# Rebalancing the expert block gather between the DMA queue and GpSimd, and reordering the TensorE attention steps

A Trainium2 kernel in raw Bass, reviewed for correctness before it was run.

## The reference

~~~python
import numpy as np
import jax
import jax.numpy as jnp
def _softmax(x, axis=-1):
    return jax.nn.softmax(x, axis=axis)
def _gelu(x):
    return jax.nn.gelu(x, approximate=True)
def _silu(x):
    return jax.nn.silu(x)
def _sigmoid(x):
    return jax.nn.sigmoid(x)
def _layernorm(x, axis=-1, eps=1e-05):
    m = jnp.mean(x, axis=axis, keepdims=True)
    v = jnp.var(x, axis=axis, keepdims=True)
    return (x - m) / jnp.sqrt(v + eps)
def _scatter_add(tgt, idx, src, axis=0):
    return tgt.at[idx].add(src)
def _segment_sum(src, seg, n):
    return jax.ops.segment_sum(src, seg, n)
kernel_name = 'mk_xattn_ffn_d1_seqx_r8_ffca9c'
def setup_inputs(seed: int=0):
    np.random.seed(seed)
    _w = jnp.asarray
    def _rec_inputs():
        import jax
        import jax.numpy as jnp
        _rk = jax.random.key(seed)
        x = -0.0002928 + 1 * jax.random.normal(jax.random.fold_in(_rk, 1), (128, 64, 128), jnp.float32)
        _lenS = 64 - jax.random.randint(jax.random.fold_in(_rk, 7), (128,), 0, max(1, 64 // 4) + 1, jnp.int32)
        _lenS2 = 64 - jax.random.randint(jax.random.fold_in(_rk, 8), (128,), 0, max(1, 64 // 4) + 1, jnp.int32)
        _ctx_1024P = jax.random.normal(jax.random.fold_in(_rk, 11), (128, 16, 128), jnp.float32)
        _ctx_1024c = jax.random.dirichlet(jax.random.fold_in(_rk, 511), 0.3 * jnp.ones((16,), jnp.float32), (128, 64))
        _ctx_1024t = jnp.einsum('bsk,bkd->bsd', _ctx_1024c, _ctx_1024P)
        _ctx_1024t = _ctx_1024t * jax.lax.rsqrt(jnp.mean(jnp.square(_ctx_1024t)) + 1e-12) * 0.953939
        ctx_1024 = -1.39393e-06 + 0.999914 * (_ctx_1024t + 0.3 * jax.random.normal(jax.random.fold_in(_rk, 611), (128, 64, 128), jnp.float32))
        return (x, ctx_1024)
    x, ctx_1024 = _rec_inputs()
    def _L0_xattn_setup():
        import jax, jax.numpy as jnp
        import numpy as np
        B, S, D, H = (2, 256, 128, 16)
        HD = D // H
        SCALE = HD ** (-0.5)
        NEG = -1000000000.0
        key = jax.random.key(seed)
        ks = jax.random.split(key, 7)
        w_std = 1.0 / np.sqrt(D)
        return {'query': jax.random.normal(ks[0], (B, S, D), dtype=jnp.float32), 'key': jax.random.normal(ks[1], (B, S, D), dtype=jnp.float32), 'value': jax.random.normal(ks[2], (B, S, D), dtype=jnp.float32), 'Wq': jax.random.normal(ks[3], (D, D), dtype=jnp.float32) * w_std, 'Wk': jax.random.normal(ks[4], (D, D), dtype=jnp.float32) * w_std, 'Wv': jax.random.normal(ks[5], (D, D), dtype=jnp.float32) * w_std, 'Wo': jax.random.normal(ks[6], (D, D), dtype=jnp.float32) * w_std}
    _L0_xattn_all = _L0_xattn_setup()
    _L0_xattn_in = {k: v for k, v in _L0_xattn_all.items() if k in ('Wq', 'Wk', 'Wv', 'Wo')}
    del _L0_xattn_all
    def _L0_ffn_setup():
        import jax, jax.numpy as jnp
        import numpy as np
        B, S, D, F, E, TOP_K = (4, 256, 128, 512, 8, 2)
        LN_EPS = 1e-05
        key = jax.random.key(seed)
        ks = jax.random.split(key, 4)
        sc = lambda fan_in: 1.0 / np.sqrt(fan_in)
        return {'x': jax.random.normal(ks[0], (B, S, D), jnp.float32), 'W1': jax.random.normal(ks[1], (E, D, F), jnp.float32) * sc(D), 'b1': jnp.zeros((E, F), jnp.float32), 'W2': jax.random.normal(ks[2], (E, F, D), jnp.float32) * sc(F), 'b2': jnp.zeros((E, D), jnp.float32), 'Wr': jax.random.normal(ks[3], (D, E), jnp.float32) * sc(D), 'br': jnp.zeros((E,), jnp.float32), 'gamma': jnp.ones((D,), jnp.float32), 'beta': jnp.zeros((D,), jnp.float32)}
    _L0_ffn_all = _L0_ffn_setup()
    _L0_ffn_in = {k: v for k, v in _L0_ffn_all.items() if k in ('W1', 'b1', 'W2', 'b2', 'Wr', 'br', 'gamma', 'beta')}
    del _L0_ffn_all
    return {'x': x, 'ctx_1024': ctx_1024, 'L0_xattn_Wq': _L0_xattn_in['Wq'], 'L0_xattn_Wk': _L0_xattn_in['Wk'], 'L0_xattn_Wv': _L0_xattn_in['Wv'], 'L0_xattn_Wo': _L0_xattn_in['Wo'], 'L0_ffn_W1': _L0_ffn_in['W1'], 'L0_ffn_b1': _L0_ffn_in['b1'], 'L0_ffn_W2': _L0_ffn_in['W2'], 'L0_ffn_b2': _L0_ffn_in['b2'], 'L0_ffn_Wr': _L0_ffn_in['Wr'], 'L0_ffn_br': _L0_ffn_in['br'], 'L0_ffn_gamma': _L0_ffn_in['gamma'], 'L0_ffn_beta': _L0_ffn_in['beta']}
def reference(x, ctx_1024, L0_xattn_Wq, L0_xattn_Wk, L0_xattn_Wv, L0_xattn_Wo, L0_ffn_W1, L0_ffn_b1, L0_ffn_W2, L0_ffn_b2, L0_ffn_Wr, L0_ffn_br, L0_ffn_gamma, L0_ffn_beta):
    import jax
    import jax.numpy as jnp
    def _L0_xattn_ref(query, key, value, Wq, Wk, Wv, Wo):
        import jax, jax.numpy as jnp
        import numpy as np
        B, S, D, H = (2, 256, 128, 16)
        HD = D // H
        SCALE = HD ** (-0.5)
        NEG = -1000000000.0
        b, sq, d = query.shape
        sk = key.shape[1]
        q = (query @ Wq.T).reshape(b, sq, H, HD).transpose(0, 2, 1, 3)
        k = (key @ Wk.T).reshape(b, sk, H, HD).transpose(0, 2, 1, 3)
        v = (value @ Wv.T).reshape(b, sk, H, HD).transpose(0, 2, 1, 3)
        scores = jnp.einsum('bhqd,bhkd->bhqk', q, k) * SCALE
        causal = jnp.arange(sq)[:, None] >= jnp.arange(sk)[None, :]
        scores = jnp.where(causal[None, None], scores, NEG)
        attn = jax.nn.softmax(scores, axis=-1)
        out = jnp.einsum('bhqk,bhkd->bhqd', attn, v)
        out = out.transpose(0, 2, 1, 3).reshape(b, sq, d)
        return out @ Wo.T
    def _L0_ffn_ref(x, W1, b1, W2, b2, Wr, br, gamma, beta):
        import jax, jax.numpy as jnp
        import numpy as np
        B, S, D, F, E, TOP_K = (4, 256, 128, 512, 8, 2)
        LN_EPS = 1e-05
        b, s, d = x.shape
        e = Wr.shape[1]
        rw = jax.nn.softmax(x.mean(axis=1) @ Wr + br, axis=-1)
        x_flat = x.reshape(-1, d)
        rw_tok = jnp.repeat(rw, s, axis=0)
        tk_w, tk_i = jax.lax.top_k(rw_tok, TOP_K)
        tk_w = jax.nn.softmax(tk_w, axis=-1)
        h = jax.nn.gelu(jnp.einsum('nd,edf->enf', x_flat, W1) + b1[:, None, :], approximate=False)
        expert_out = jnp.einsum('enf,efd->end', h, W2) + b2[:, None, :]
        onehot = jax.nn.one_hot(tk_i, e, dtype=x.dtype)
        cw = jnp.einsum('nk,nke->ne', tk_w, onehot)
        out = jnp.einsum('ne,end->nd', cw, expert_out).reshape(b, s, d)
        y = out + x
        mu = y.mean(axis=-1, keepdims=True)
        var = y.var(axis=-1, keepdims=True)
        return (y - mu) / jnp.sqrt(var + LN_EPS) * gamma + beta
    x = x + _L0_xattn_ref(_layernorm(x, axis=-1), ctx_1024, ctx_1024, L0_xattn_Wq, L0_xattn_Wk, L0_xattn_Wv, L0_xattn_Wo)
    x = x + _L0_ffn_ref(_layernorm(x, axis=-1), L0_ffn_W1, L0_ffn_b1, L0_ffn_W2, L0_ffn_b2, L0_ffn_Wr, L0_ffn_br, L0_ffn_gamma, L0_ffn_beta)
    return x
_drawn_inputs = setup_inputs
def setup_inputs(seed=0):
    import zlib
    import numpy as np
    out = dict(_drawn_inputs(seed))
    spreads = {'L0_ffn_b1': (0.0, 0.372),
     'L0_ffn_b2': (0.0, 0.273),
     'L0_ffn_br': (0.0, 0.1),
     'L0_ffn_gamma': (1.0, 0.2),
     'L0_ffn_beta': (0.0, 0.1)}
    factors = {}
    for name, (base, spread) in spreads.items():
        noise = np.random.default_rng([zlib.crc32(name.encode()), seed]).standard_normal(out[name].shape)
        drawn = base * np.exp(spread * noise) if base else spread * noise
        out[name] = jnp.asarray(drawn.astype(out[name].dtype))
    for name, factor in factors.items():
        out[name] = (out[name] * factor).astype(out[name].dtype)
    return out
~~~

## The kernel before

This version passed the check below.

Parts that the change does not touch are left out, as marked.

~~~python
from contextlib import ExitStack
import numpy as np
import concourse.bass as bass
from concourse import mybir
F32 = mybir.dt.float32
F32R = mybir.dt.float32r
BF16 = mybir.dt.bfloat16
I32 = mybir.dt.int32
ALU = mybir.AluOpType
ACT = mybir.ActivationFunctionType
AX = mybir.AxisListType
NB, S, D = 128, 64, 128
H, HD = 16, 8
E, F = 8, 512
FC = F // 128
SCALE = HD ** -0.5
EPS = 1e-5
MASKED = -1e30
NT = NB // 2
NP = NT // 2
GB = 8
HALF = GB // 2 * S
MAXBLK = (2 * NB + (GB - 1) * E) // GB
SLOTS = (MAXBLK + 1) * GB
NOBATCH = NB
def ge(eng, sem, n):
    if isinstance(n, int) and n <= 0:
        return
    eng.wait_ge(sem, n)
LOGIT, EXPW, PROB, TIE, CAND, PICK1, REST, PICK2, CWR, SEL, POS, SLOT = range(12)
def settle(eng, sem):
    eng.wait_ge(sem, 1)
def build(nc, x, ctxT, wq, wk, wv, wo, w1, b1, w2, b2, wr, br, gamma, beta, out):
    es = ExitStack()
    with es:
        def sb(name, shape, dt=F32):
            return es.enter_context(nc.sbuf_tensor(name, shape, dt))
        def sem(name):
            return es.enter_context(nc.semaphore(name))
        X = sb("x_res", [128, NT, D])
        ZT = sb("zT", [128, (NB + GB) * S])
        YT = sb("yT", [128, (NB + GB) * S])
        W1R = sb("w1_raw", [128, 2, F])
        W2R = sb("w2_raw", [128, 2, F])
        B1A = sb("b1_all", [128, E + 1, FC])
        B2A = sb("b2_all", [128, D])
        WR = sb("wr", [128, E])
        BR = sb("br", [128, E])
        GAM = sb("gamma_bc", [128, D])
        BET = sb("beta_bc", [128, D])
        WQ = sb("wq", [128, D])
        WK = sb("wk", [128, D])
        WV = sb("wv", [128, 2, D // 2])
        WO = sb("wo", [128, D])
        WOZ = sb("wo_half", [128, 2, D])
# ... lines 56 to 69 left out
        IOT = sb("iota_int", [128, SLOTS], I32)
        bcol = sb("batch_minus_filler", [128, 2])
        CT = sb("ctxT_pair", [128, 2, 256])
        XN = sb("xn", [128, 2, D])
        XK = sb("xnT_and_kT", [128, 512])
        QR = sb("q_by_row_group", [128, 2, 4, 4, S])
        KM = sb("k_by_head", [128, 2, 4, 4, S])
        VM = sb("v_blocks", [128, 2, 4, 8, 2, HD])
        SS = sb("scores_shifted", [128, 2, 512])
        PP = sb("probs", [128, 4, 512])
        PT = sb("probsT", [128, 2, 512])
        AT = sb("attnT", [128, 2, 2, 128])
        MX = sb("row_max", [128, 2, 8])
        SM = sb("row_sum", [128, 2, 8])
        RC = sb("row_sum_recip", [128, 2, 8])
# ... lines 85 to 92 left out
        ZZ = sb("z_pair", [128, 2, D])
        ZS = sb("z_sums", [128, NB])
        RL = sb("router", [128, 12, E])
        RV = sb("router_cols", [128, 17])
        CWT = sb("combine_T", [E, 128 + 24])
        NE1 = sb("expert_counts", [E, 4])
        NEI = sb("expert_counts_int", [E, 2], I32)
        NEB = sb("expert_blocks_bc", [E, 128])
        STI = sb("block_starts_int", [128, E + 1], I32)
        IDX = sb("slot_batch_int", [1, SLOTS], I32)
        OH = PP[:, 2:4, 0:SLOTS]
        OHF = PP[:, 1, 0:SLOTS]
        CW = sb("slot_weight", [128, SLOTS])
        XR = PP[:, 0:1, :].rearrange("p a (h t) -> p (a h) t", h=2)
        XGH = sb("gather_hi", [128, 2, HALF], F32R)
        XGL = sb("gather_lo", [128, 2, HALF], F32R)
# ... lines 109 to 113 left out
        G = QR[:, :, :, :, :].rearrange("p a b c d -> p (a b c d)").rearrange("p (h c t) -> p h c t", h=2, c=FC)
        GH = sb("gelu_hi", [128, 2, FC, HALF], F32R)
        GL = sb("gelu_lo", [128, 2, FC, HALF], F32R)
# ... lines 117 to 120 left out
        CWX = [SS[:, 0, :], SS[:, 1, :], PT[:, 0, :], PT[:, 1, :]]
        YN = KM[:, :, :, :, :].rearrange("p a b c d -> p (a b c d)").rearrange("p (k m d) -> p k m d", k=4, m=4)
        bank = [es.enter_context(nc.psum_tensor(f"bank{n}", [128, 512], F32)) for n in range(8)]
# ... lines 124 to 143 left out
        p_r, v_r, a_r, v_rt, a_yt = sem("p_route"), sem("v_route"), sem("a_route"), sem("v_top_two"), sem("a_yT")
        d_xr = [sem("d_gather_half0"), sem("d_gather_half1")]
        g_xr = sem("g_gather_last")
        a_hi, g_lo = sem("a_gather_hi"), sem("g_gather_lo")
        a_whi, g_w0, v_w, v_b1 = (sem("a_weights_hi"), sem("g_weights_0_split"), sem("v_weights_split"),
# ... lines 149 to 154 left out
        p_y, v_bn3, v_mv3, g_eps3, g_rs3, v_nb3 = (sem("p_y"), sem("v_bn3"), sem("v_mv3"), sem("g_eps3"),
                                                   sem("g_rstd3"), sem("v_shift3"))
        v_bn3p, v_mv3p, a_ynp = sem("v_bn3_part"), sem("v_mv3_part"), sem("a_y_normed_part")
        v_gam, v_outp = sem("v_gamma"), sem("v_out_part")
        a_cw = sem("a_token_weights")
        a_yn, g_gam, v_out = sem("a_y_normed"), sem("g_gamma"), sem("v_out")
        block = es.enter_context(nc.Block())
        def load_values(engine, cells, least, most, unchecked=None):
            return nc.values_load_multi_w_load_instructions(cells, engines=(engine,), min_val=least, max_val=most,
                                                            skip_runtime_bounds_check_because=unchecked)[1]
        def expert_bounds(engine, e2):
            return load_values(engine, STI[0:1, bass.ds(2 * e2, 3)], 0, MAXBLK)
        def half_batches(engine, g, half):
            return load_values(engine, IDX[0:1, bass.ds(8 * g + 4 * half, 4)], 0, NB + GB - 1,
                               "a batch or filler by the one-hots")
        def hidden_bank(half, c):
            return bank[c if half == 0 else (4, 5, 0, 1)[c]]
        @block.sync
        def _(sp):
            def load_expert(w1e, w2e, par):
                sp.dma_start(W1R[:, par, :], w1e).then_inc(d_ex[par], 16)
                sp.dma_start(W2R[:, par, :].rearrange("p (c d) -> p c d", d=D),
                             w2e.rearrange("(c p) d -> p c d", p=128)).then_inc(d_ex[par], 16)
            def gather(g):
                for half in range(2):
                    b = half_batches(mybir.EngineType.SP, g, half)
                    sp.wait_ge(g_lo, 2 * g + (half + 1))
                    for k in range(3):
                        sp.dma_start(XR[:, half, S * k:S * k + S],
                                     ZT[:, bass.ds(b[k] * S, S)]).then_inc(d_xr[half], 16)
            def gather_experts(e2, more):
                bounds = expert_bounds(mybir.EngineType.SP, e2)
                for par in range(2):
                    with sp.Fori(bounds[par], bounds[par + 1]) as g:
                        gather(g)
                    if not more and par == 0:
                        sp.wait_ge(v_w, E - 1)
                        load_expert(w1[0], w2[0], 0)
                    elif more:
                        settle(sp, v_setup)
                        sp.wait_ge(v_w, 2 * e2 + (par + 1))
                        load_expert(w1[bass.ds(2 * e2 + (par + 2), 1)].rearrange("o p f -> (o p) f"),
                                    w2[bass.ds(2 * e2 + (par + 2), 1)].rearrange("o f d -> (o f) d"), par)
                return bounds[2]
            xv = x.rearrange("(t p) d -> p t d", p=128)
            sp.dma_start(X[:, 0:4, :], xv[:, 0:4, :]).then_inc(d_x, 16)
            for w_sb, w_dram in ((WQ[:, :], wq), (WK[:, :], wk), (WV[:, :, :], wv), (WO[:, :], wo)):
                sp.dma_start(w_sb, w_dram).then_inc(d_w, 16)
            for p in range(2):
                sp.dma_start(CT[:, p, :], ctxT[:, 256 * p:256 * p + 256]).then_inc(d_ct[p], 16)
            for w_sb, w_dram in ((B1A[:, 0:E, :], b1), (WR[:, :], wr),
                                 (BR[:, :], br.partition_broadcast(128)),
                                 (GAM[:, :], gamma.partition_broadcast(128)),
                                 (BET[:, :], beta.partition_broadcast(128))):
                sp.dma_start(w_sb, w_dram).then_inc(d_late, 16)
# ... lines 210 to 213 left out
            with sp.Fori(1, NP // 2 - 1) as i:
                sp.wait_ge(d_x, 16 * i + 16)
                sp.dma_start(X[:, bass.ds(i * 4 + 4, 4), :], xv[:, bass.ds(i * 4 + 4, 4), :]).then_inc(d_x, 16)
                for par in range(2):
                    sp.wait_ge(p_v, 2 * i + (par - 1))
                    sp.dma_start(CT[:, par, :], ctxT[:, bass.ds(i * 512 + par * 256, 256)]).then_inc(d_ct[par], 16)
            for par in range(2):
                sp.wait_ge(p_v, NP - 3 + par)
# ... lines 222 to 233 left out
            with sp.Fori(0, 4) as o:
                for k in range(4):
                    sp.wait_ge(v_out, o * 4 + (k + 1))
                    sp.dma_start(ov[:, bass.ds(o * 16 + 4 * k, 4), :], YN[:, k, :, :]).then_inc(d_out[k], 16)
            for k in range(4):
                sp.wait_ge(d_out[k], 80)
        @block.tensor
        def _(pe):
            def prep_xk(P, par):
# ... lines 243 to 246 left out
                nc.tensor.matmul(J0[:, 256:512], WK[:, :], CT[:, par, :], start=True, stop=True).then_inc(p_xk, 1)
            def prep_q(P):
                ge(pe, a_xk, P + 1)
                nc.tensor.matmul(J0[:, 0:256], WQ[:, :], XK[:, 0:256], start=True, stop=True).then_inc(p_q, 1)
# ... lines 251 to 272 left out
            def turn(i, k):
                U = 8 * i + k
# ... lines 275 to 279 left out
                mm.then_inc(p_t, 1)
            def attend(i, k):
                U, P, T, s, par = 8 * i + k, 2 * i + k // 4, 4 * i + k // 2, k % 4, k // 4 % 2
                if s == 0:
# ... lines 284 to 292 left out
            def project(T, t, z_before, v_before):
                ge(pe, a_at, T + 1)
                ge(pe, v_x2, T)
                ge(pe, a_zt, z_before)
                ge(pe, a_v, v_before)
                for b in range(2):
                    for r2 in range(2):
                        mm = nc.tensor.matmul(J1[64 * b:64 * b + 64, 0:D], AT[:, t, b, 64 * r2:64 * r2 + 64],
                                              WOZ[:, r2, :], start=(r2 == 0), stop=(r2 == 1))
                mm.then_inc(p_w, 1)
            def turn_z(P, x2_before):
                ge(pe, a_z, P + 1)
                ge(pe, v_x2, x2_before)
                if isinstance(P, int):
                    ge(pe, a_zt, P)
                for k in range(2):
                    mm = nc.tensor.transpose(J1[:, 128 * k:128 * k + 128], ZZ[:, k, :], ident[:, :])
                mm.then_inc(p_zt, 1)
            def steps(i):
                static = isinstance(i, int)
                for u in range(8):
                    P, U, s, h = 2 * i + u // 4, 8 * i + u, u % 4, u // 4
                    more = not static or P + 1 < NP
                    if not static or U < NB:
                        scores(i, u)
                    if not static or 0 <= U - 3 < NB:
                        turn(i, u - 3)
                    if s == 0 and more:
                        pe.wait_ge(d_ct[(h + 1) % 2], 16 * i + 16 * (h + 1))
                        prep_xk(P + 1, (h + 1) % 2)
                    if not static or 0 <= U - 4 < NB:
                        attend(i, u - 4)
                    if s == 1 and more:
                        prep_q(P + 1)
                    if s == 0 and (not static or 0 <= P - 2 < NP):
                        project(4 * i + (2 * h - 3), 1, P - 3, P + 1 if not static else min(P + 1, NP))
                    if s == 1 and (not static or 0 <= P - 3 < NP):
                        turn_z(P - 3, 4 * i + 2 * h - 2 if not static else min(2 * P - 2, NT))
                    if s == 2 and (not static or 0 <= P - 1 < NP):
                        project(4 * i + (2 * h - 2), 0, P - 2, P + 1 if not static else min(P + 1, NP))
                    if s == 3 and more:
                        prep_v(P + 1, (h + 1) % 2, 4 * i + 2 * h - 1)
            pe.wait_ge(g_const, 1)
            pe.wait_ge(d_w, 64)
            pe.wait_ge(d_ct[0], 16)
            prep_xk(0, 0)
            prep_q(0)
            prep_v(0, 0, 0)
            pe.wait_ge(g_const, 3)
            pe.wait_ge(v_setup, 4)
            steps(0)
            steps(1)
            with pe.Fori(2, NB // 8 - 1) as i:
                steps(i)
            steps(NB // 8 - 1)
            steps(NB // 8)
            turn_z(NP - 1, NT)
            pe.wait_ge(d_late, 96)
            pe.wait_ge(v_zs, NP)
            pe.wait_ge(a_q, NP)
            nc.tensor.matmul(J0[:, 0:E], ZS[:, :], WR[:, :], start=True, stop=True).then_inc(p_r, 1)
            pe.wait_ge(v_r, 2)
            pe.wait_ge(a_zt, NP)
            nc.tensor.transpose(J1[0:E, 0:128], RL[:, CWR, :], ident[:, :])
            nc.tensor.matmul(A_ps[0][:, 0:E], before[:, :], RL[:, SEL, :], start=True, stop=True)
            nc.tensor.matmul(A_ps[1][0:E, 0:1], RL[:, SEL, :], ones[:, 0:1], start=True, stop=True).then_inc(p_r, 1)
# ... lines 359 to 369 left out
            with pe.Fori(0, E // 2) as e2:
                bounds = expert_bounds(mybir.EngineType.PE, e2)
                for par in range(2):
                    pe.wait_ge(v_w, 2 * e2 + (par + 1))
                    pe.nop().then_inc(p_begun, 1)
                    with pe.Fori(bounds[par], bounds[par + 1]) as g:
                        for half in range(2):
                            pe.wait_ge(g_lo, 2 * g + (half + 3))
                            for c in range(FC):
                                last = 8 * g + 4 * half + c + (3 if (half, c) in ((0, 0), (0, 1), (1, 2), (1, 3)) else 1)
                                pe.wait_ge(a_g, last)
                                cols, ps = slice(128 * c, 128 * c + 128), hidden_bank(half, c)[:, 0:HALF]
# ... lines 382 to 385 left out
                        for half in range(2):
                            pe.wait_ge(v_c, 8 * g + (4 * half + 4))
                            ps = bank[6 + half][:, 0:HALF]
                            for c in range(FC):
                                pe.wait_ge(g_gl if c < 2 else v_gl, 4 * g + (2 * half + c % 2 + 5))
                                cols = slice(128 * c, 128 * c + 128)
                                nc.tensor.matmul(ps, W2H[:, par, cols], GH[:, half, c, :], start=(c == 0), stop=False)
# ... lines 393 to 395 left out
                            mm.then_inc(p_o, 1)
            blocks = pe.value_load(STI[0:1, E:E + 1], min_val=1, max_val=MAXBLK)
            pe.wait_ge(v_c, 8 * blocks + 8)
            for n in range(NT // 4):
# ... lines 400 to 408 left out
        def _(act):
            def prep_v(P, par):
                act.wait_ge(p_v, P + 1)
                ge(act, p_pv, 4 * P - 4)
                for j2 in range(2):
                    rows = slice(64 * j2, 64 * j2 + 64)
                    ins = nc.scalar.activation(VM[rows, par, :, :, j2, :].rearrange("p b g d -> p (b g) d"),
                                               J1[rows, 0:256].rearrange("p (n d) -> p n d", d=HD), ACT.Copy)
                    ins.then_inc(a_vh if j2 == 0 else a_v, 1)
            def prep_xk(P):
                act.wait_ge(p_xk, P + 1)
                ge(act, g_km, P)
                ge(act, p_q, P)
                nc.scalar.activation(XK[:, :], J0[:, :], ACT.Copy).then_inc(a_xk, 1)
            def prep_q(P, par):
                act.wait_ge(p_q, P + 1)
                ge(act, p_s, 4 * P - 4)
                for r in range(4):
                    rows = slice(32 * r, 32 * r + 32)
                    nc.scalar.activation(QR[rows, par, :, r, :], J0[rows, 0:256].rearrange("p (b q) -> p b q", q=S),
                                         ACT.Copy).then_inc(a_q if r == 3 else a_qp, 1)
            def norm1(P):
                act.wait_ge(v_sh1, P + 1)
                ge(act, p_xk, P)
                for k in range(2):
                    nc.scalar.activation(XN[:, k, :], X[:, bass.ds(2 * P + k, 1), :].rearrange("p o d -> p (o d)"),
                                         ACT.Identity, bias=SH1[:, k:k + 1],
                                         scale=RS1[:, k:k + 1]).then_inc(a_xnp if k == 0 else a_xn, 1)
            def norm2(P):
                act.wait_ge(v_sh2, P + 1)
                ge(act, p_zt, P)
                for k in range(2):
                    nc.scalar.activation(ZZ[:, k, :], X[:, bass.ds(2 * P + k, 1), :].rearrange("p o d -> p (o d)"),
                                         ACT.Identity, bias=SH2[:, k:k + 1],
                                         scale=RS2[:, k:k + 1]).then_inc(a_zp if k == 0 else a_z, 1)
            def keep_z(P):
                act.wait_ge(p_zt, P + 1)
                nc.scalar.activation(ZT[:, bass.ds(P * 256, 256)], J1[:, 0:256], ACT.Copy).then_inc(a_zt, 1)
            def steps(i):
                static = isinstance(i, int)
                for u in range(8):
                    P, U, s, h = 2 * i + u // 4, 8 * i + u, u % 4, u // 4
                    more = not static or P + 1 < NP
                    if s == 0 and (not static or 1 <= P < NP):
                        prep_v(P, h)
                    if not static or 0 <= U - 1 < NB:
                        act.wait_ge(v_sub, U)
                        ge(act, p_t, U - 4)
                        nc.scalar.activation(PP[:, (u - 1) % 4, :], SS[:, (u - 1) % 2, :], ACT.Exp,
                                             scale=SCALE).then_inc(a_exp, 1)
                    if s == 1 and more:
                        prep_xk(P + 1)
                    if s == 2 and more:
                        prep_q(P + 1, (h + 1) % 2)
                    if not static or 0 <= U - 3 < NB:
                        act.wait_ge(p_t, U - 2)
                        ge(act, p_pv, U - 4)
                        nc.scalar.activation(PT[:, (u - 3) % 2, :], T_ps[(u - 3) % 2][:, :],
                                             ACT.Copy).then_inc(a_pt, 1)
                    if s == 3 and (not static or P + 2 < NP):
                        norm1(P + 2)
                    if s == 0 and (not static or 0 <= P - 3 < NP):
                        norm2(P - 3)
                    if u % 2 == 1 and (not static or 0 <= U - 5 < NB):
                        t = (u - 5) // 2 % 2
                        act.wait_ge(p_pv, U - 3)
                        ge(act, p_w, 4 * i + (u // 2 - 3))
                        nc.scalar.activation(AT[:, t, :, :].rearrange("p b q -> p (b q)"),
                                             A_ps[t][:, 0:256], ACT.Copy).then_inc(a_at, 1)
                    if s == 1 and (not static or 0 <= P - 3 < NP):
                        keep_z(P - 3)
            act.wait_ge(g_const, 1)
# ... lines 481 to 483 left out
            act.wait_ge(v_setup, 2)
            prep_q(0, 0)
            act.wait_ge(v_setup, 3)
            prep_v(0, 0)
            norm1(1)
            steps(0)
            steps(1)
            with act.Fori(2, NB // 8 - 1) as i:
                steps(i)
            steps(NB // 8 - 1)
            steps(NB // 8)
            norm2(NP - 1)
            keep_z(NP - 1)
            def split_hi(loads, par):
                act.wait_ge(d_ex[par], 32 * loads)
                nc.scalar.activation(W1H[:, par, :], W1R[:, par, :], ACT.Copy).then_inc(a_whi, 1)
                nc.scalar.activation(W2H[:, par, :], W2R[:, par, :], ACT.Copy).then_inc(a_whi, 1)
            act.wait_ge(v_r, 1)
            nc.scalar.activation(RL[:, EXPW, :], RL[:, LOGIT, :], ACT.Exp, bias=RV[:, 1:2]).then_inc(a_r, 1)
            act.wait_ge(v_rt, 1)
            nc.scalar.activation(RV[:, 9:10], RV[:, 8:9], ACT.Exp).then_inc(a_r, 1)
            split_hi(1, 0)
            act.wait_ge(g_const, 6)
            act.wait_ge(a_zt, NP)
            nc.scalar.activation(YT[:, :], ZT[:, :], ACT.Copy).then_inc(a_yt, 1)
            nc.scalar.activation(RV[:, 15:16], RV[:, 8:9], ACT.Gelu)
            act.nop().then_inc(a_g, 8)
            act.wait_ge(v_r, 6)
            def gather_hi(g, half):
                act.wait_ge(d_xr[half], 48 * g + 48)
                act.wait_ge(g_xr, 2 * g + (half + 1))
                act.wait_ge(p_h, 8 * g + (4 * half + 4))
                nc.scalar.activation(XGH[:, half, :], XR[:, half, :], ACT.Copy).then_inc(a_hi, 1)
            for half in range(2):
                gather_hi(0, half)
            with act.Fori(0, E // 2) as e2:
                bounds = expert_bounds(mybir.EngineType.Activation, e2)
                for par in range(2):
                    settle(act, v_setup)
                    act.wait_ge(p_o, 2 * bounds[par] + 2)
                    split_hi(e2 + (par + 1), 1 - par)
                    act.wait_ge(v_b1, 2 * e2 + (par + 1))
                    with act.Fori(bounds[par], bounds[par + 1]) as g:
                        for half in range(2):
                            for c in range(FC):
                                ps, b1e = hidden_bank(half, c)[:, 0:HALF], B1E[:, par, c:c + 1]
                                act.wait_ge(p_h, 8 * g + (4 * half + c + 9))
                                if c == 0:
                                    act.wait_ge(p_o, 2 * g + (half + 1))
                                act.wait_ge(g_gl if c < 2 else v_gl, 4 * g + (2 * half + c % 2 + 1))
                                if c == 0:
                                    nc.scalar.activation(GH[:, half, c, :], ps, ACT.Gelu, bias=b1e).then_inc(a_gh, 1)
                                nc.scalar.activation(G[:, half, c, :], ps, ACT.Gelu, bias=b1e).then_inc(a_g, 1)
                        for half in range(2):
                            gather_hi(g + 1, half)
            def token_weights(n, k):
                nc.scalar.activation(CWX[k][0:E, :].rearrange("p (b q) -> p b q", q=S),
                                     CWT[:, bass.ds(8 * n, 8)].unsqueeze(2).to_broadcast([E, 8, S]),
                                     ACT.Copy).then_inc(a_cw, 1)
            blocks = load_values(mybir.EngineType.Activation, STI[0:1, E:E + 1], 1, MAXBLK)[0]
# ... lines 544 to 547 left out
            with act.Fori(0, 4) as o:
                for k in range(4):
# ... lines 550 to 552 left out
                    for m in range(4):
                        nc.scalar.activation(YN[:, k, m, :], bank[k][:, 128 * m:128 * m + 128], ACT.Identity,
                                             bias=NB3[:, k, m:m + 1],
                                             scale=RS3[:, k, m:m + 1]).then_inc(a_yn if m == 3 else a_ynp, 1)
        @block.vector
        def _(dve):
# ... lines 559 to 563 left out
            def stats1(P):
# ... lines 565 to 569 left out
                for k in range(2):
                    nc.vector.bn_stats(ST1[:, k, :], X[:, bass.ds(2 * P + k, 1), :].rearrange("p o d -> p (o d)")
                                       ).then_inc(v_bn1, 1)
                settle(dve, v_setup)
# ... lines 574 to 584 left out
            def residual(T):
                xt = X[:, bass.ds(T, 1), :].rearrange("p o d -> p (o d)")
                dve.wait_ge(p_w, T + 1)
                nc.vector.tensor_tensor(xt, J1[:, 0:D], xt, ALU.add).then_inc(v_x2, 1)
            def stats2(T, k):
                xt = X[:, bass.ds(T, 1), :].rearrange("p o d -> p (o d)")
                settle(dve, v_setup)
                dve.wait_ge(v_x2, T + 1)
# ... lines 593 to 597 left out
            def zsum(P):
                dve.wait_ge(a_zt, P + 1)
                nc.vector.reduce_sum(ZS[:, bass.ds(4 * P, 4)],
                                     ZT[:, bass.ds(256 * P, 256)].rearrange("p (b q) -> p b q", q=S),
                                     AX.X).then_inc(v_zs, 1)
# ... lines 603 to 761 left out
            def stats3(o, c):
                k = c % 4
                dve.wait_ge(p_y, 4 * o + (c + 1))
                for m in range(4):
                    nc.vector.bn_stats(ST3[:, k, m, :],
                                       bank[k][:, 128 * m:128 * m + 128]).then_inc(v_bn3 if m == 3 else v_bn3p, 1)
                settle(dve, v_setup)
                dve.wait_ge(v_bn3, 4 * o + (c + 1))
                for m in range(4):
                    nc.vector.bn_aggr(MV3[:, k, m, :], ST3[:, k, m, :]).then_inc(v_mv3 if m == 3 else v_mv3p, 1)
            def shift3(o, c):
                k = c % 4
# ... lines 774 to 776 left out
            def finish(o, c):
# ... lines 778 to 783 left out
                nc.vector.tensor_tensor(YN[:, k, 3:4, :], YN[:, k, 3:4, :],
                                        X[:, bass.ds(16 * o + (4 * c + 3), 1), :], ALU.add).then_inc(v_out, 1)
            dve.wait_ge(g_xb, NP)
            for c in range(4):
# ... lines 788 to 801 left out
        def _(pool):
# ... lines 803 to 810 left out
            def fill(*pairs):
                for t, v in pairs:
                    chain[0] += 1
                    nc.gpsimd.memset(t, v).then_inc(g_chain, 1)
                pool.wait_ge(g_chain, chain[0])
            fill((eps[:, :], EPS), (minus_half[:, :], -0.5), (ident[:, :], 0.0))
# ... lines 817 to 830 left out
            def rstd(mv, rs, eps_sem, rs_sem, n):
                nc.gpsimd.tensor_tensor(rs, mv, eps[:, 0:rs.shape[-1]], ALU.add).then_inc(eps_sem, 1)
                pool.wait_ge(eps_sem, n)
                nc.gpsimd.tensor_tensor(rs, rs, minus_half[:, 0:rs.shape[-1]], ALU.pow).then_inc(rs_sem, 1)
            def rstd1(P):
                pool.wait_ge(v_mv1, 2 * P + 2)
# ... lines 837 to 842 left out
            def spread_k(P, par, batches):
                pool.wait_ge(a_xk, P + 1)
                ge(pool, p_s, 4 * P - 4)
                for b in batches:
                    ins = nc.gpsimd.tensor_tensor(KM[:, par, b, :, :],
                                                  XK[:, 256 + S * b:256 + S * b + S].unsqueeze(1)
                                                  .to_broadcast([128, 4, S]),
                                                  jmask[:, :].unsqueeze(2).to_broadcast([128, 4, S]), ALU.mult)
                    ins.then_inc(g_km if b == 3 else g_kmb, 1)
            def x_plus_beta(P, tile):
                pool.wait_ge(a_z, P + 1)
                xp = X[:, bass.ds(tile, 2), :]
                nc.gpsimd.tensor_tensor(xp, xp, BET[:, :].unsqueeze(1).to_broadcast([128, 2, D]),
                                        ALU.add).then_inc(g_xb, 1)
            def steps(i):
                static = isinstance(i, int)
                for u in range(8):
                    P, U, s, h = 2 * i + u // 4, 8 * i + u, u % 4, u // 4
                    more = not static or P + 1 < NP
                    if s in (1, 2) and more:
                        spread_k(P + 1, (h + 1) % 2, (2 * s - 2, 2 * s - 1))
                    if not static or 0 <= U - 1 < NB:
                        k = (u - 1) % 8
                        pp = PP[:, k % 4, :].rearrange("p (n k) -> p n k", k=S)
                        pool.wait_ge(v_rcp, U)
                        nc.gpsimd.tensor_tensor(pp, pp, RC[:, k % 2, :].unsqueeze(2).to_broadcast([128, 8, S]),
                                                ALU.mult).then_inc(g_norm, 1)
                    if s == 0 and (not static or 0 <= P - 4 < NP):
                        x_plus_beta(P - 4, 4 * i + (2 * h - 8))
                    if s == 1 and (not static or P + 2 < NP):
                        rstd1(P + 2)
                    if s == 2 and (not static or 0 <= P - 2 < NP):
                        rstd2(P - 2, h)
            rstd1(0)
# ... lines 877 to 883 left out
            keep(before[:, :], ALU.is_gt, 0, [[1, 128]], -1)
            link(nc.gpsimd.iota(IOT[:, 0:1], pattern=[[0, 1]], base=-NOBATCH, channel_multiplier=1))
            link(nc.gpsimd.tensor_copy(bcol[:, 0:1], IOT[:, 0:1]))
            link(nc.gpsimd.iota(IOT[:, :], pattern=[[1, SLOTS]], base=0, channel_multiplier=0))
            link(nc.gpsimd.tensor_copy(iota_e[:, :], IOT[:, 0:E]))
            pool.nop().then_inc(g_const, 1)
            steps(1)
            with pool.Fori(2, NB // 8 - 1) as i:
                steps(i)
            steps(NB // 8 - 1)
            steps(NB // 8)
            x_plus_beta(NP - 2, NT - 4)
            x_plus_beta(NP - 1, NT - 2)
            link(nc.gpsimd.tensor_copy(iota_s[:, :], IOT[:, :]))
            link(nc.gpsimd.iota(IOT[:, :], pattern=[[0, SLOTS // GB], [1, GB]], base=0, channel_multiplier=0))
            link(nc.gpsimd.tensor_copy(iota_f[:, :], IOT[:, :]))
            pool.nop().then_inc(g_const, 1)
            pool.wait_ge(a_pt, NB)
            pool.wait_ge(p_pv, NB)
            for t in (ZT[:, NB * S:], B1A[:, E, :], CWT[:, 128:], SS[:, :, :], PT[:, :, :]):
                link(nc.gpsimd.memset(t, 0.0))
            pool.nop().then_inc(g_const, 1)
            pool.wait_ge(a_whi, 2)
            nc.gpsimd.tensor_tensor(W1L[:, 0, :], W1R[:, 0, :], W1H[:, 0, :], ALU.subtract).then_inc(g_w0, 1)
            nc.gpsimd.tensor_tensor(W2L[:, 0, :], W2R[:, 0, :], W2H[:, 0, :], ALU.subtract).then_inc(g_w0, 1)
            pool.nop().then_inc(g_lo, 2)
            pool.nop().then_inc(g_gl, 4)
            def gather_lo(g, half):
                pool.wait_ge(a_hi, 2 * g + (half + 1))
                nc.gpsimd.tensor_tensor(XGL[:, half, :], XR[:, half, :], XGH[:, half, :],
                                        ALU.subtract).then_inc(g_lo, 1)
            def gather_last(g, half):
                b = pool.value_load(IDX[0:1, bass.ds(8 * g + (4 * half + 3), 1)], min_val=0, max_val=NB + GB - 1)
                nc.gpsimd.tensor_copy(XR[:, half, 3 * S:4 * S], ZT[:, bass.ds(b * S, S)]).then_inc(g_xr, 1)
            pool.wait_ge(v_r, 6)
            pool.wait_ge(a_zt, NP)
            for half in range(2):
                gather_last(0, half)
            for half in range(2):
                gather_lo(0, half)
            blocks = pool.value_load(STI[0:1, E:E + 1], min_val=1, max_val=MAXBLK)
            with pool.Fori(0, blocks) as g:
                for half in range(2):
                    pool.wait_ge(p_o, 2 * g + (half + 1))
                    for c in range(2):
                        if c == 0:
                            pool.wait_ge(a_g, 8 * g + (4 * half + 9))
                        else:
                            pool.wait_ge(v_gh, 6 * g + (3 * half + 1))
                        nc.gpsimd.tensor_tensor(GL[:, half, c, :], G[:, half, c, :], GH[:, half, c, :],
                                                ALU.subtract).then_inc(g_gl, 1)
                    gather_last(g + 1, half)
                for half in range(2):
                    gather_lo(g + 1, half)
            def rstd3(o, c):
                pool.wait_ge(v_mv3, 4 * o + (c + 1))
                rstd(MV3[:, c % 4, :, 1], RS3[:, c % 4, :], g_eps3, g_rs3, 4 * o + (c + 1))
            def scale3(o, c):
                yn = YN[:, c % 4, 0:3, :]
                pool.wait_ge(a_yn, 4 * o + (c + 1))
                nc.gpsimd.tensor_tensor(yn, yn, GAM[:, :].unsqueeze(1).to_broadcast([128, 3, D]),
                                        ALU.mult).then_inc(g_gam, 1)
            for c in range(4):
                rstd3(0, c)
                if c >= 1:
                    scale3(0, c - 1)
            with pool.Fori(1, 4) as o:
                for c in range(4):
                    rstd3(o, c)
                    scale3(o, c - 1)
            scale3(3, 3)
def kernel(**inputs):
    import concourse.bacc as bacc
    from concourse.bass_utils import run_bass_kernel_spmd
    a = {k: np.asarray(v) for k, v in inputs.items()}
    wvT = a["L0_xattn_Wv"].T.reshape(D, 4, 2, 2, HD)
    wv = wvT.transpose(0, 3, 1, 2, 4)
    wv = wv.reshape(D, 2, 2, 2, 2, HD).transpose(0, 1, 2, 4, 3, 5)
    woT = a["L0_xattn_Wo"].T.reshape(2, 2, 2, 2, HD, D)
# ... lines 963 to 980 left out
    args = {k: nc.dram_tensor("in_" + k, v.shape, F32, kind="ExternalInput").ap() for k, v in arrays.items()}
    out = nc.dram_tensor("out", (NB * S, D), F32, kind="ExternalOutput").ap()
# ... lines 983 to 986 left out
~~~

## The change

Each expert block gathers eight batches of `ZT` into `XR`. The change moves one more of them, batch 2 of half 1, from a DMA to a GpSimd copy, so that half 1 waits for two DMAs rather than three. The counts on `d_xr` and `g_xr` follow from `DMA_BATCHES`. In the attention phase TensorE now issues `attend` before the next pair's `prep_xk`, and `turn_z` before `prep_q`, so that work whose inputs are ready does not queue behind a projection.

~~~diff
--- before.py
+++ after.py
@@ -21,8 +21,9 @@
 GB = 8
 HALF = GB // 2 * S
 MAXBLK = (2 * NB + (GB - 1) * E) // GB
 SLOTS = (MAXBLK + 1) * GB
+DMA_BATCHES = (3, 2)
 NOBATCH = NB
 def ge(eng, sem, n):
     if isinstance(n, int) and n <= 0:
         return
@@ -178,9 +179,9 @@
             def gather(g):
                 for half in range(2):
                     b = half_batches(mybir.EngineType.SP, g, half)
                     sp.wait_ge(g_lo, 2 * g + (half + 1))
-                    for k in range(3):
+                    for k in range(DMA_BATCHES[half]):
                         sp.dma_start(XR[:, half, S * k:S * k + S],
                                      ZT[:, bass.ds(b[k] * S, S)]).then_inc(d_xr[half], 16)
             def gather_experts(e2, more):
                 bounds = expert_bounds(mybir.EngineType.SP, e2)
@@ -316,19 +317,19 @@
                     if not static or U < NB:
                         scores(i, u)
                     if not static or 0 <= U - 3 < NB:
                         turn(i, u - 3)
+                    if not static or 0 <= U - 4 < NB:
+                        attend(i, u - 4)
                     if s == 0 and more:
                         pe.wait_ge(d_ct[(h + 1) % 2], 16 * i + 16 * (h + 1))
                         prep_xk(P + 1, (h + 1) % 2)
-                    if not static or 0 <= U - 4 < NB:
-                        attend(i, u - 4)
-                    if s == 1 and more:
-                        prep_q(P + 1)
                     if s == 0 and (not static or 0 <= P - 2 < NP):
                         project(4 * i + (2 * h - 3), 1, P - 3, P + 1 if not static else min(P + 1, NP))
                     if s == 1 and (not static or 0 <= P - 3 < NP):
                         turn_z(P - 3, 4 * i + 2 * h - 2 if not static else min(2 * P - 2, NT))
+                    if s == 1 and more:
+                        prep_q(P + 1)
                     if s == 2 and (not static or 0 <= P - 1 < NP):
                         project(4 * i + (2 * h - 2), 0, P - 2, P + 1 if not static else min(P + 1, NP))
                     if s == 3 and more:
                         prep_v(P + 1, (h + 1) % 2, 4 * i + 2 * h - 1)
@@ -509,10 +510,10 @@
             nc.scalar.activation(RV[:, 15:16], RV[:, 8:9], ACT.Gelu)
             act.nop().then_inc(a_g, 8)
             act.wait_ge(v_r, 6)
             def gather_hi(g, half):
-                act.wait_ge(d_xr[half], 48 * g + 48)
-                act.wait_ge(g_xr, 2 * g + (half + 1))
+                act.wait_ge(d_xr[half], 16 * DMA_BATCHES[half] * g + 16 * DMA_BATCHES[half])
+                act.wait_ge(g_xr, 3 * g + (2 * half + 1))
                 act.wait_ge(p_h, 8 * g + (4 * half + 4))
                 nc.scalar.activation(XGH[:, half, :], XR[:, half, :], ACT.Copy).then_inc(a_hi, 1)
             for half in range(2):
                 gather_hi(0, half)
@@ -911,15 +912,16 @@
             def gather_lo(g, half):
                 pool.wait_ge(a_hi, 2 * g + (half + 1))
                 nc.gpsimd.tensor_tensor(XGL[:, half, :], XR[:, half, :], XGH[:, half, :],
                                         ALU.subtract).then_inc(g_lo, 1)
-            def gather_last(g, half):
-                b = pool.value_load(IDX[0:1, bass.ds(8 * g + (4 * half + 3), 1)], min_val=0, max_val=NB + GB - 1)
-                nc.gpsimd.tensor_copy(XR[:, half, 3 * S:4 * S], ZT[:, bass.ds(b * S, S)]).then_inc(g_xr, 1)
+            def gather_copy(g, half, k):
+                b = pool.value_load(IDX[0:1, bass.ds(8 * g + (4 * half + k), 1)], min_val=0, max_val=NB + GB - 1)
+                nc.gpsimd.tensor_copy(XR[:, half, S * k:S * k + S], ZT[:, bass.ds(b * S, S)]).then_inc(g_xr, 1)
             pool.wait_ge(v_r, 6)
             pool.wait_ge(a_zt, NP)
-            for half in range(2):
-                gather_last(0, half)
+            gather_copy(0, 0, 3)
+            gather_copy(0, 1, 2)
+            gather_copy(0, 1, 3)
             for half in range(2):
                 gather_lo(0, half)
             blocks = pool.value_load(STI[0:1, E:E + 1], min_val=1, max_val=MAXBLK)
             with pool.Fori(0, blocks) as g:
@@ -931,9 +933,13 @@
                         else:
                             pool.wait_ge(v_gh, 6 * g + (3 * half + 1))
                         nc.gpsimd.tensor_tensor(GL[:, half, c, :], G[:, half, c, :], GH[:, half, c, :],
                                                 ALU.subtract).then_inc(g_gl, 1)
-                    gather_last(g + 1, half)
+                    if half == 0:
+                        gather_copy(g + 1, 0, 3)
+                        gather_copy(g + 1, 1, 2)
+                    else:
+                        gather_copy(g + 1, 1, 3)
                 for half in range(2):
                     gather_lo(g + 1, half)
             def rstd3(o, c):
                 pool.wait_ge(v_mv3, 4 * o + (c + 1))
~~~

## The check

The check is the build for the chip, then a run in the instruction-level simulator with its race detector on. The run must end, and the outputs must be finite and agree with the reference within bounds. The ways it can end:

A. it passes
B. a data race: two accesses to the same memory (SBUF, PSUM or DRAM) that nothing orders, a PSUM bank conflict among them
C. a semaphore race: a wait that different increments can meet, or an increment or clear that is not ordered with a wait and can change what the wait sees
D. deadlock or hang: instructions wait on each other for ever, whether the build finds the cycle, the simulator stops, or the run times out
E. NaN or inf turns up in an output or on the way
F. wrong values: finite, but they differ from the reference by more than the check allows
G. a read of memory that was never written or still holds another tile's data, or an access out of bounds
H. the build refuses the kernel: no space, an operand or instruction that the hardware rules do not allow, or a check of the builder such as low-precision accumulation
I. the chip stops the program with an error

## The review, before the run

**WAR on `XR[:, 1, 2S:3S]` (least trusted place).** Inside the block loop, `gather_copy(g + 1, 1, 2)` now runs in the `half == 0` branch. The slice's readers for block g are ACT's `gather_hi(g, 1)` and GpSimd's own `gather_lo(g, 1)`.
- The ACT read is closed. GpSimd passed `pool.wait_ge(a_hi, 2 * g + (half + 1))`, that is 2g+2, before it issued `gather_lo(g, 1)`.
- GpSimd's own read has no semaphore proof. The waits before the copy are `p_o >= 2g+1`, `a_g >= 8g+9` and `v_gh >= 6g+1`. Through TensorE's `g_lo >= 2g+3` they prove only `gather_lo(g, 0)`.
- The old half-1 copy came after `a_g >= 8g+13`, which also implied `g_lo >= 2g+4`.
- What remains is program order on one engine: a read, then two `GL` subtractions and one copy, then the write.
- The Trainium skill's GPSIMD Engine Reference says each Q7 core owns sixteen partitions and starts its share of the next instruction after finishing its share of the last. It warns about reading what a *different* core wrote. Here both instructions touch the same partitions, and it is a write after a read, so the order holds. Only a detector that ignores program order for WAR would object.

**The other copies.** `gather_copy(g+1, 0, 3)` and `gather_copy(g+1, 1, 3)` keep their old proofs. The remaining DMAs write k=0..2 of half 0 and k=0..1 of half 1, disjoint from the copies. They still wait `g_lo >= 2g+half+1`, which with the initial 2 means `gather_lo(g-1, half)` is done.

**`g_xr` counts.**
- The prologue makes 3 increments in the order (0,3), (1,2), (1,3). Each trip adds 3 in the same order.
- `gather_hi(g, half)` waits for `3g + 2*half + 1`. Half 0 at g=0 needs 1 and half 1 needs 3.
- At g=1 they need 4 and 6, which are the first and third copies of trip 0. One engine makes every increment, in order.

**`d_xr` counts.** Half 0 gets 48 per block and half 1 gets 32. The waits are 48g+48 and 32g+32. Block g+1's DMAs are held by `g_lo`, so a later block cannot fill an earlier count.

**Liveness of the gather.** The copies add no wait. `gather_hi(g+1, 1)` needs the third copy of trip g, which precedes `gather_lo(g+1, ...)` on GpSimd. No cycle appears.

**Bounds.** MAXBLK is 39 and SLOTS is 320. The last copy index is 8·39+7 = 319, inside `IDX`. Half 1 on the sync engine uses only `b[0]` and `b[1]`. Every slice of `XR` is still written before its first read.

**TensorE, `attend` before `prep_xk`.** At step U with s=0, `attend(U-4)` needs the `PT` copy from ACT step U-1. That copy depends on `turn(U-4)` and older work, never on `p_xk = P+2`. The `VM` data and the freed `A_ps` bank come from earlier ACT steps too. `attend` uses `A_ps`, while `prep_xk` writes `J0`. The visible `p_pv` waits protect `VM`, `PT` and `AT`, and none uses the count as proof of `prep_xk`.

**TensorE, `turn_z` before `prep_q`.**
- `turn_z(P-3)` waits for `a_z` from ACT step s=0 and for `v_x2 >= 2P-2`, whose `project(2P-3)` ran at s=0.
- ACT needs `p_q = P+2` only at s=2, after `keep_z(P-3)`, so nothing `turn_z` waits for can depend on the delayed `prep_q`.
- In the loop `turn_z` skips its own `a_zt` wait. `project` at s=0 still supplies `a_zt >= P-3`, and `a_z` implies `prep_v(P)` has finished reading `J1`.
- `prep_q` writes `J0` after `a_xk`, as before, and the accumulation groups stay in separate banks.

**Numerics and build.** The copied values are the same fp32 bytes, and the `XGH`/`XGL` split is untouched. The extra `value_load` and `tensor_copy` have the form already used.

The omitted sync and vector lines could hold a stale count on `d_xr` or `g_xr`. The visible structure gives no reason for one.

Chances: A 0.63, B 0.24, C 0.02, D 0.06, E 0.01, F 0.02, G 0.01, H 0.01, I 0.00.

Forecast: A.

## The result

The version failed with a data race.

~~~text
RaceCondition: Single-core race (core 0)
WRITE(probs) without proper synchronization with prior op READ(probs) which is Pool instruction #459, but this WRITE is only synchronized with Pool instructions through #458.
Prior Instruction I-4885 :  PL TensorTensor wait:S[a_gather_hi]>=2 out=[dt.float32r@gather_lo_set+256:[[512, 128], [1, 256]]] in=[dt.float32@probs_set+256:[[2048, 128], [1, 256]], dt.float32r@gather_hi_set+256:[[512, 128], [1, 256]]] op=AluOpType.subtract  update:S[g_gather_lo]++1
Current Instruction I-4958 :  PL TensorCopy out=[dt.float32@probs_set+384:[[2048, 128], [1, 64]]] in=[dt.float32@zT_set:R[Pool_tmp_4963][[8704, 128], [1, 64]]]  update:S[g_gather_last]++1
~~~

## The repair

A later version passed the same check. Against the failing version:

~~~diff
--- before.py
+++ after.py
@@ -930,18 +930,19 @@
                     for c in range(2):
                         if c == 0:
                             pool.wait_ge(a_g, 8 * g + (4 * half + 9))
                         else:
                             pool.wait_ge(v_gh, 6 * g + (3 * half + 1))
                         nc.gpsimd.tensor_tensor(GL[:, half, c, :], G[:, half, c, :], GH[:, half, c, :],
                                                 ALU.subtract).then_inc(g_gl, 1)
                     if half == 0:
                         gather_copy(g + 1, 0, 3)
+                        pool.wait_ge(g_lo, 2 * g + 4)
                         gather_copy(g + 1, 1, 2)
                     else:
                         gather_copy(g + 1, 1, 3)
                 for half in range(2):
                     gather_lo(g + 1, half)
             def rstd3(o, c):
                 pool.wait_ge(v_mv3, 4 * o + (c + 1))
                 rstd(MV3[:, c % 4, :, 1], RS3[:, c % 4, :], g_eps3, g_rs3, 4 * o + (c + 1))
             def scale3(o, c):
~~~

## Why

**The two accesses.** The tool names two Pool instructions.
- The earlier one is the subtraction with `wait:S[a_gather_hi]>=2`, reading `probs_set+256` over 256 columns. `XR` lives in `PP[:, 0:1, :]`, and half 1 begins at column 256. The literal 2 is `a_hi` at g=0, half=1, so this is the prologue's `gather_lo(0, 1)`.
- The later one is a `TensorCopy` to `probs_set+384`, 64 columns wide. Column 384 is 256 + 2·64, so it is k=2 of half 1. The prologue's own `gather_copy(0, 1, 2)` comes before that read. The write is therefore the loop's `gather_copy(g + 1, 1, 2)`, and with a prologue instruction as its prior reader it fits trip g=0.

It is a write after a read inside one engine.

**What the write was ordered after.** `g_lo` starts at 2 from `pool.nop().then_inc(g_lo, 2)`. `gather_lo(0, 0)` raises it to 3 and `gather_lo(0, 1)` to 4. In trip 0 of the half-0 branch, Pool waits for `a_g >= 9` and `v_gh >= 1`. The first GELU of half 0 follows TensorE's `pe.wait_ge(g_lo, 2 * g + (half + 3))`, which is 3 there. That chain proves `gather_lo(0, 0)` complete and no more.

The message agrees: the read is Pool instruction #459 and the write is synchronized "through #458". The two subtractions are adjacent in code, so #458 is most naturally `gather_lo(0, 0)`. The message does not name it.

Two `GL` subtractions and `gather_copy(1, 0, 3)` lie between the read and the write. They add program order but no wait on the read's completion, and the detector does not take Pool program order as ordering this write after that read.

**Why the earlier version passed.** The k=2 slice of half 1 was then written by a DMA behind `sp.wait_ge(g_lo, 2 * g + (half + 1))`, which is 4 for block 1, the count that `gather_lo(0, 1)` reaches. The Pool copy of k=3, `gather_last(g + 1, 1)`, ran in the half-1 iteration, after `pool.wait_ge(a_g, 8 * g + (4 * half + 9))`, that is 13 at g=0. The GELU behind that count follows TensorE's wait for `g_lo >= 4`, which covers `gather_lo(0, 1)`. The change replaced that DMA by a Pool copy that stands behind neither wait.

**The repair.** Its one added line, `pool.wait_ge(g_lo, 2 * g + 4)`, stands between the two copies.
- At trip g, `g_lo` can be at most 2 + 2(g+1) = 2g+4 at that point, and it gets there only when `gather_lo(g, 1)` has completed. The wait is exact on every trip.
- The awaited subtraction comes earlier in Pool's code, in the prologue or the previous trip, so the wait adds no cycle.
- `gather_copy(g + 1, 0, 3)` may stay above it, because its Pool reader is covered by `g_lo >= 2g+3`. `gather_copy(g + 1, 1, 3)` keeps the old half-1 proof.

The line creates a real completion edge between the read and the write, so it cures the missing ordering rather than hiding it. The later version passed the same check.

The `DMA_BATCHES` counts, the new `g_xr` arithmetic and the TensorE reordering have nothing to do with the fault. The repair leaves them all as they were. Moving `gather_copy(g + 1, 1, 2)` into the half-1 branch would also put it behind the old half-1 proof, with the same order of `g_xr` increments (not run).

**Not settled.** The result prints one race and no output to compare. No run shows a value actually corrupted.

## On a chip

Probably only the checker objects: the Trainium skill's GPSIMD Engine Reference has each Q7 core serve its own sixteen partitions and start the next instruction once its share of the last is done, and the read and the write here cover the same partitions. Its stated hazard is reading what a different core wrote, and it does not address this write after read, so harmlessness is an inference. No chip run is shown.

## The review in hindsight

The review found the place. It named the slice, worked out that the waits "prove only `gather_lo(g, 0)`", and noted that the old copy had the `g_lo >= 2g+4` proof. That is the tool's message almost exactly.

The step that went wrong is the weight put on the conclusion: "it is a write after a read, so the order holds. Only a detector that ignores program order for WAR would object." The check includes the race detector, so the question was whether the detector credits Pool program order. The review named the kind of detector that would object, which is what happened, but left B only 0.24 on the strength of a page about the chip.

The kernel itself suggested otherwise. Pool waits on its own semaphores between dependent instructions: `rstd` has `pool.wait_ge(eps_sem, n)` between its two operations, and `fill` ends with `pool.wait_ge(g_chain, chain[0])`. Neither case is a write after a read, so they are a hint and no more. The DMA that this copy replaced is closer: for block g+1 it had waited for exactly `g_lo >= 2g+4`. Once the copy had been found to have no such proof, B deserved more than 0.24. The other sections, on counts, liveness and TensorE order, agree with a repair that left those parts untouched.

## What to carry to other kernels

When an access moves earlier in a software pipeline or to another engine, list the waits it used to stand behind and work out which earlier accesses each one proved complete. For a read followed by a write on the same engine, check whether a semaphore chain shows the read complete before the write; in this run on Pool, the instructions lying between them did not count as one for the race detector. When another engine's progress had supplied that proof in passing, a wait on the reader's own semaphore can restore it; check that its count cannot be met before that read completes.
